# A change to a kernel

A Trainium2 kernel in raw Bass. Each change is traced through the code before it is run; then its result is given, and at the end why.

## The inputs

From the reference program:

~~~python
kernel_name = 'mk_adaln_attn_ffn_d1_seqx_r4_c9ca4f'
~~~

The reference program's inputs, by name, type and shape:

~~~text
x: float32 [4, 512, 512]
fside_BxSxS_0: float32 [4, 512, 512]
cond_512: float32 [4, 128]
L0_cond_w: float32 [512]
L0_cond_u: float32 [512]
L0_attn_ln1_g: float32 [512]
L0_attn_ln1_b: float32 [512]
L0_attn_ln2_g: float32 [512]
L0_attn_ln2_b: float32 [512]
L0_attn_tm_w: float32 [512]
L0_attn_tm_u: float32 [512]
L0_attn_tm_mu_r: float32 [512]
L0_attn_tm_mu_k: float32 [512]
L0_attn_tm_mu_v: float32 [512]
L0_attn_tm_Wr: float32 [512, 512]
L0_attn_tm_Wk: float32 [512, 512]
L0_attn_tm_Wv: float32 [512, 512]
L0_attn_tm_Wout: float32 [512, 512]
L0_attn_cm_mu_r: float32 [512]
L0_attn_cm_mu_k: float32 [512]
L0_attn_cm_Wr: float32 [512, 512]
L0_attn_cm_Wk: float32 [512, 512]
L0_attn_cm_Wv: float32 [512, 512]
L0_cond2_w: float32 [512]
L0_cond2_u: float32 [512]
L0_ffn_gate_w: float32 [32, 512]
L0_ffn_gate_bias: float32 [32]
L0_ffn_fc1_w: float32 [256, 512]
L0_ffn_fc2_w: float32 [512, 256]
L0_ffn_w1: float32 [32, 256, 256]
L0_ffn_w2: float32 [32, 256, 256]
L0_ffn_shared_up_w: float32 [1024, 512]
L0_ffn_shared_down_w: float32 [512, 1024]
~~~

## The kernel

This version passes the check below. Parts that the changes do not touch are left out, as marked.

~~~python
import math
from contextlib import ExitStack
import concourse.bass as bass
from concourse import mybir
F32 = mybir.dt.float32
ALU = mybir.AluOpType
ACT = mybir.ActivationFunctionType
AX = mybir.AxisListType
P = 128
VECTORS = ['cond_w', 'cond2_w', 'cond_u', 'cond2_u', 'tm_u', 'ln1_g', 'ln1_b', 'ln2_g', 'ln2_b',
           'mu_r', 'mu_k', 'mu_v', 'cm_mu_r', 'cm_mu_k']
SQUARES = ['Wr', 'Wk', 'Wv', 'Wout', 'cWr', 'cWk', 'cWv']
# ... lines 13 to 17 left out
class Steps:
    def __init__(self, eng, sem):
        self.eng, self.sem, self.base, self.n = eng, sem, 0, 0
    def did(self, instruction):
        instruction.then_inc(self.sem, 1)
        self.n += 1
    def wait(self):
        self.eng.wait_ge(self.sem, self.base + self.n)
    def rebase(self, base):
        self.base, self.n = base, 0
def build(nc, A):
    B, C, T = A['xT'].shape
    K = C // P
    E = A['gateT'].shape[1]
    LAT = A['fc1T'].shape[1]
    KL = LAT // P
    INTER = A['w1T'].shape[2]
    KI = INTER // P
    SH = A['upT'].shape[1]
# ... lines 37 to 39 left out
    G = 4
    EG = E // G
# ... lines 42 to 48 stand in the diff
    slots_in = nc.dram_tensor("slots_in", [SLOT_BLOCKS, P, ROW], F32).ap()
    sums = [nc.dram_tensor(f"sums{r}", [B * T + P, LAT], F32).ap() for r in range(RING)]
    xs_dram = nc.dram_tensor("xs_scratch", [B, C, T], F32).ap()
    ctx = ExitStack()
    with ctx:
        limit = 212800 // 4
        arena = ctx.enter_context(nc.sbuf_tensor("arena", [P, limit], F32))
        psum = ctx.enter_context(nc.psum_tensor("banks", [P, 8, 512], F32))
        top = [0]
        def place(*dims):
            n = math.prod(dims)
            at = top[0]
            top[0] += (n + 7) // 8 * 8
            assert top[0] <= limit, (top[0], limit)
            v = arena[:, at:at + n]
            if len(dims) == 1:
                return v
            names = 'abcd'[:len(dims)]
            return v.rearrange(f"p ({' '.join(names)}) -> p {' '.join(names)}",
                               **{c: d for c, d in zip(names, dims)})
        def sem(name):
# ... lines 70 to 74 left out
        out_scale = small[:, 4:8]
# ... lines 76 to 82 left out
        over_rest, floors, log_rest, bonus_b, caps = (place(2, K, B) for _ in range(5))
        ini = place(2, 2)
        MIXES = ['mu_r', 'mu_k', 'mu_v', 'cm_mu_r', 'cm_mu_k']
        mix_columns = place(3, len(MIXES), K)
# ... lines 87 to 89 left out
        W = {n: place(K, C) for n in SQUARES}
        H = place(K, T)
        MR, MK, MV = (place(K, T) for _ in range(3))
        NR, NK = (place(K, T) for _ in range(2))
        PROD = place(K, T)
        R2S = place(K, T)
        K2S = MK
# ... lines 97 to 115 stand in the diff
        EU, EUV = (place(2, T) for _ in range(2))
        F = place(2, 2, T)
        INV = place(T)
        Q2 = place(2, T)
# ... lines 120 to 126 stand in the diff
        STAT = psum[:, 5, :]
        def dcol_of(table, it):
            return table[:, it['w'], it['k'], bass.ds(it['b'], 1)]
# ... lines 130 to 149 stand in the diff
            selected ranked routed ident_ready slots_zeroed0 slots_zeroed1 sums_zeroed zero_ready scattered
            weighed up_mm up_relu up_ready down_mm down_evac w1_loaded w2_loaded
# ... lines 152 to 155 left out
        w_loaded = {n: sem("loaded_" + n) for n in SQUARES}
        xs_in = [sem(f"xs_in{b}") for b in range(B)]
        y_added = [sem(f"y_added{r}") for r in range(RING)]
        sums_loaded = [sem(f"sums_loaded{b}") for b in range(B)]
        def item(i, half, b, k, w, par):
            return dict(i=i, half=half, b=b, k=k, w=w, par=par, prev=None)
        first_items = [item(k, k // 2, 0, k, 0, k % 2) for k in range(K)]
        ORDER = [(1, 0)] + [(0, k) for k in range(K)] + [(1, k) for k in range(1, K)]
        def body_items(b):
            return [item(8 * b + j, 4 * b + j // 2, b - 1 if w else b + 1, k, w, j % 2)
                    for j, (w, k) in enumerate(ORDER)]
        second_items = [item(K + k, (K + k) // 2, 1, k, 0, k % 2) for k in range(K)]
        last_items = [item(8 * (B - 1) + j, 4 * (B - 1) + j // 2, B - 2 + j // K, j % K, 1, j % 2) for j in range(8)]
        def view(dram, b):
            return dram[b].rearrange("(k p) t -> p k t", p=P)
# ... lines 171 to 175 left out
        XS = place(B, K, T)
# ... lines 177 to 233 left out
        FC2 = place(KL, C)
        after = top[0]
# ... lines 236 to 244 left out
        def ld(sp, dst, name):
            return sp.dma_start(dst, A[name].rearrange("(k p) d -> p k d", p=P))
        def pair(dram, i):
            return dram[bass.ds(2 * i, 2)].rearrange("c p d -> p c d")
        def xg_load(sp, i, q, h):
            if not (isinstance(i, int) and i < 4):
                sp.wait_ge(S['t1_mm'], i - 3)
# ... lines 252 to 257 stand in the diff
                ld(sp, FG[:, :, 0:LAT], 'fc1T').then_inc(S['fg_loaded'], 16)
# ... lines 259 to 273 stand in the diff
            quarter = E // 4
# ... lines 275 to 300 left out
            for b in range(B):
                for m in range(K):
                    sp.wait_ge(S['out_ready'], 4 * b + m + 1)
# ... lines 304 to 311 stand in the diff
            pool.wait_ge(S['ident_ready'], 1)
# ... lines 313 to 326 left out
            for n in range(NT):
                if n % TT == 0:
                    pool.wait_ge(S['weighed'], n // TT + 1)
                for j in range(TOPK):
                    pool.indirect_dma_start(rows_in, bass.IndirectOffsetOnAxis(ap=POSU[:, n, j:j + 1], axis=0),
# ... lines 332 to 346 left out
        def fg_tiles(pe, tiles):
            for n in tiles:
# ... lines 349 to 351 left out
                if tt == 0:
                    pe.wait_ge(*((xs_in[b], 16) if b < B - 1 else (S['xs_ready'], 4 * B)))
                if n == 8:
                    pe.wait_ge(S['v2_evac'], 4 * B)
# ... lines 356 to 362 left out
        def logits(act, tiles):
            for n in tiles:
                act.wait_ge(S['fg_mm'], n + 1)
                act.activation(SC[:, n], bank(FG_BANK[n])[:, LAT:LAT + E], ACT.Copy).then_inc(S['logits_copied'], 1)
        def rows(dve, tiles):
            for n in tiles:
                dve.wait_ge(S['logits_copied'], n + 1)
                dve.tensor_copy(XLR[:, n, 0:LAT], bank(FG_BANK[n])[:, 0:LAT]).then_inc(S['rows_copied'], 1)
        def part2_pe(pe):
            def product(out, w, x, m, kt):
                for k in range(kt):
                    ins = pe.matmul(out, w[:, k, m * P:(m + 1) * P], x[k], start=(k == 0), stop=(k == kt - 1))
                return ins
            def shared(b, between=lambda: None, after=KS - 1):
# ... lines 377 to 380 left out
                for m in range(KS):
# ... lines 382 to 384 left out
                    product(bank(n % 3), UPW, [XS[:, b, k] for k in range(K)], m, K).then_inc(S['up_mm'], 1)
# ... lines 386 to 390 left out
                for m in range(K):
# ... lines 392 to 394 left out
                    product(bank(3 + n % 2), DOWNW, [HS[:, k] for k in range(KS)], m, KS).then_inc(S['down_mm'], 1)
# ... lines 396 to 477 left out
            def latent(b):
# ... lines 479 to 481 left out
                for k in range(KL):
                    for tt in range(TT):
                        ins = pe.transpose(bank(3 + 2 * (b % 2) + k)[:, tt * P:(tt + 1) * P],
                                           YR[:, b * TT + tt, k * P:(k + 1) * P], IDENT)
                    ins.then_inc(S['yT_mm'], 1)
            def fc2(b):
                pe.wait_ge(S['yT_ready'], KL * (b + 1))
                for m in range(K):
                    if b:
                        pe.wait_ge(S['out_ready'], 4 * (b - 1) + m + 1)
                    product(bank((7, 0, 1, 2)[m]), FC2, [YL[:, b % 2, k] for k in range(KL)], m, KL)\
# ... lines 493 to 495 left out
            for b in range(B):
                latent(b)
# ... lines 498 to 505 stand in the diff
                for m in range(KS):
# ... lines 507 to 510 left out
                    act.activation(HS[:, m], bank(n % 3), ACT.Relu).then_inc(S['up_relu'], 1)
# ... lines 512 to 518 left out
            def relu(i, q, h):
                act.wait_ge(S['m1_mm'], i + 1)
                if not (isinstance(i, int) and i < 2):
                    act.wait_ge(S['t2_mm'], i - 1)
                act.activation(HB[:, q % 2].rearrange("p c i -> p (c i)"), bank(2 + q % 2), ACT.Relu)\
                   .then_inc(S['h_relu'], 1)
            def hT(i, q, h):
                act.wait_ge(S['t2_mm'], i + 1)
                if not (isinstance(i, int) and i < 2):
                    act.wait_ge(S['m2_mm'], i - 1)
                act.activation(HTB[:, q % 2].rearrange("p c k s -> p (c k s)"), bank(4 + q % 2), ACT.Copy)\
# ... lines 530 to 537 left out
            def four(h, first, last):
                for q in range(4):
                    if not (last and q > 2):
# ... lines 541 to 551 left out
            for b in range(B):
                for k in range(KL):
# ... lines 554 to 556 left out
                    act.activation(YL[:, b % 2, k], bank(3 + 2 * (b % 2) + k), ACT.Copy).then_inc(S['yT_ready'], 1)
        def part2_dve(dve, step):
            def did(ins):
# ... lines 560 to 567 stand in the diff
            dve.memset(MANY, 1.0)
# ... lines 569 to 662 left out
            def xT(i, q, h):
# ... lines 664 to 666 left out
                dve.tensor_copy(XTB[:, q % 2].rearrange("p c k s -> p (c k s)"), bank(q % 2)).then_inc(S['xT_copied'], 1)
# ... lines 668 to 710 left out
            def out(b):
                for m in range(K):
                    dve.wait_ge(S['fc2_mm'], 4 * b + m + 1)
                    dve.tensor_tensor(XN[:, b, m], XN[:, b, m], bank((7, 0, 1, 2)[m]), ALU.add).then_inc(S['out_ready'], 1)
# ... lines 715 to 722 left out
        def down_tile(dve, b, m):
            n = K * b + m
            dve.wait_ge(S['down_mm'], n + 1)
            dve.tensor_tensor(XN[:, b, m], XN[:, b, m], bank(3 + n % 2), ALU.add).then_inc(S['down_evac'], 1)
        def down(dve, b):
            for m in range(K):
                down_tile(dve, b, m)
# ... lines 730 to 735 stand in the diff
                sp.sem_inc(S['sp_settled'], 1)
            def load_key(it):
                par = it['par']
                if not (isinstance(it['i'], int) and it['i'] < 2):
# ... lines 740 to 780 stand in the diff
                    sp.wait_ge(S['zero_ready'], 2)
# ... lines 782 to 788 left out
            def iteration(b, prev, nxt, items, following):
                for n, it in enumerate(items):
# ... lines 791 to 798 stand in the diff
                        zero_slots(2 * n)
# ... lines 800 to 825 stand in the diff
                load_key(it)
            for n in SQUARES[:3]:
                sp.dma_start(W[n], A[n].rearrange("(k p) d -> p k d", p=P)).then_inc(w_loaded[n], 16)
# ... lines 829 to 831 left out
            sp.dma_start(XF, view(A['xT'], 0)).then_inc(S['first_x_loaded'], 16)
            for n in SQUARES[3:]:
                sp.dma_start(W[n], A[n].rearrange("(k p) d -> p k d", p=P)).then_inc(w_loaded[n], 16)
            iteration(0, False, True, second_items, body_items(1)[0])
# ... lines 836 to 845 stand in the diff
            def mid(it):
# ... lines 847 to 856 left out
                pool.tensor_tensor(F[:, par, 0], F[:, par, 0], INV, ALU.mult).then_inc(S['scaled_by_inv'], 1)
            def gate_product(b, m):
                pool.wait_ge(S['k_evac'], 4 * b + m + 1)
                if m == 0 and not (isinstance(b, int) and b == 0):
                    pool.wait_ge(S['o_mm'], 4 * b)
                pool.tensor_tensor(PROD[:, m], SRt, SKt, ALU.mult).then_inc(S['gates_ready'], 1)
# ... lines 863 to 875 left out
            def add_x(b, m):
                if m == 0:
                    pool.wait_ge(S['z2_ready'], b + 1)
                    pool.wait_ge(S['xf_loaded'], 16 * (b + 1))
                whole = XN[:, bass.ds(b, 1), m].rearrange("p o t -> p (o t)")
                pool.tensor_tensor(whole, whole, XF[:, m], ALU.add).then_inc(S['x_summed'], 1)
# ... lines 882 to 894 left out
        def _(act):
# ... lines 896 to 902 left out
            act.activation(tf, bank(7)[:, 0:B], ACT.Sigmoid).then_inc(S['cond_ready'], 1)
# ... lines 904 to 915 left out
            def slot(it, nx):
                if nx is not None:
                    pre(nx)
                post(it)
            def gates(b, m):
                act.wait_ge(S['gates_ready'], 4 * b + m)
                act.wait_ge(S['r_mm'], 4 * b + m + 1)
                act.activation(SRt, bank(RKV[m % 2][0]), ACT.Sigmoid).then_inc(S['r_evac'], 1)
                act.wait_ge(S['k_mm'], 4 * b + m + 1)
                act.activation(SKt, bank(RKV[m % 2][1]), ACT.Sigmoid, bias=tmu[:, m:m + 1]).then_inc(S['k_evac'], 1)
            def square(which, b):
                act.wait_ge(S[f'z{which}_ready'], b + 1)
                if which == 2:
# ... lines 929 to 931 left out
                dst = MR if which == 1 else NR
                act.activation(dst, H, ACT.Square).then_inc(S[f'sq{which}_ready'], 1)
            def rsqrt(which, b):
                act.wait_ge(S[f'var{which}_done'], b + 1)
                if which == 2 and isinstance(b, int):
                    act.wait_ge(S['xs_ready'], 4 * b)
                step.did(act.activation(RS, STAT, ACT.Ln, bias=eps_col))
                step.wait()
                act.activation(RS, RS, ACT.Exp, scale=-0.5).then_inc(S[f'rs{which}_ready'], 1)
            act.wait_ge(S['mix_columns'], len(MIXES))
            act.wait_ge(S['shifts_ready'], 1)
            def own(which, b):
# ... lines 944 to 949 stand in the diff
                        act.activation(out[:, k], H[:, k], ACT.Identity, scale=column(MUG, name, k),
                                       bias=shift_b[:, which - 1, k:k + 1]).then_inc(S[f'own{which}_ready'], 1)
            def sig_first_x():
                act.wait_ge(S['first_x_loaded'], 16)
# ... lines 954 to 969 stand in the diff
            def sig_new(b):
                for m in range(K):
                    act.wait_ge(S['xnew_ready'], 4 * b + m + 1)
                    if m >= 2:
                        act.wait_ge(S['xs_ready'], 4 * b + m - 1)
                    act.activation((TMP, RS)[m % 2], XN[:, bass.ds(b, 1), m].rearrange("p o t -> p (o t)"), ACT.Sigmoid).then_inc(S['xnew_sig'], 1)
            def front(b):
                square(1, b)
                rsqrt(1, b)
# ... lines 979 to 981 left out
            def iteration(b, nxt):
                items = body_items(b) if nxt else last_items
                nexts = items[1:] + [body_items(b + 1)[0] if nxt else None]
                gates(b, 0)
# ... lines 986 to 1020 stand in the diff
            act.wait_ge(S['rest_ready'], 1)
# ... lines 1022 to 1026 left out
            for it, nx in zip(first_items, first_items[1:] + [second_items[0]]):
                slot(it, nx)
# ... lines 1029 to 1033 left out
            for n in range(K):
                if n in (1, 3):
                    gates(0, n // 2)
# ... lines 1037 to 1045 stand in the diff
            own(1, 1)
            base, one = step.n, 8 + 2
# ... lines 1048 to 1056 left out
            rsqrt(2, B - 1)
            logits(act, range(4, 6))
# ... lines 1059 to 1067 stand in the diff
        def _(dve):
            step = Steps(dve, S['dve_step'])
# ... lines 1070 to 1074 left out
            dve.tensor_scalar(tmu, vec[:, VECTORS.index('tm_u')], GATE_SHIFT, None, ALU.add)
            for n, name in enumerate(MIXES):
                mu, g, shift = (vec[:, VECTORS.index(v)] for v in
# ... lines 1078 to 1083 left out
            for n in range(2):
                ins = dve.tensor_copy(shift_b[:, n], vec[:, VECTORS.index(f'ln{n + 1}_b')])
            ins.then_inc(S['shifts_ready'], 1)
            dve.wait_ge(S['mix_columns'], len(MIXES))
            dve.wait_ge(S['cond_ready'], 1)
            dve.memset(ones, 1.0 / C).then_inc(S['ones_ready'], 1)
# ... lines 1090 to 1116 left out
            def xn(b, m):
                return XN[:, bass.ds(b, 1), m].rearrange("p o t -> p (o t)")
# ... lines 1119 to 1125 left out
            def fwd(it):
                i, par = it['i'], it['par']
                dve.wait_ge(S['keys_exp'], i + 1)
                if not (isinstance(i, int) and i < 2):
                    dve.wait_ge(S['fin_done'], i - 1)
# ... lines 1131 to 1154 left out
                   .then_inc(S['euv_ready'], 1)
# ... lines 1156 to 1167 stand in the diff
                dve.wait_ge(S['fwd_done'], it['i'] + 1)
# ... lines 1169 to 1174 stand in the diff
            def product(b, m):
                dve.wait_ge(S['gates_ready'], 4 * b + m + 1)
                dve.wait_ge(S['v_mm'], 4 * b + m + 1)
                dve.tensor_tensor(PROD[:, m], PROD[:, m], bank(RKV[m % 2][2]), ALU.mult).then_inc(S['v_evac'], 1)
            def y_stage(b, ks=range(K)):
                for k in ks:
# ... lines 1181 to 1187 stand in the diff
            def residual(b, m):
                dve.wait_ge(S['o_mm'], 4 * b + m + 1)
                dve.tensor_tensor(xn(b, m), xn(b, m), bank(O_BANK[m]), ALU.add).then_inc(S['o_evac'], 1)
            def center(which, b):
                dve.wait_ge(S[f'mean{which}_done'], b + 1)
                mean = psum[:, 5:6, :].to_broadcast([P, K, T])
                dve.tensor_tensor(H, xn_all(b), mean, ALU.subtract).then_inc(S[f'z{which}_ready'], 1)
            def normalise(which, b):
                dve.wait_ge(S[f'rs{which}_ready'], b + 1)
                step.did(dve.scalar_tensor_tensor(TMP, STAT, eps_col, RS, ALU.add, ALU.mult))
                step.wait()
                step.did(dve.tensor_tensor(TMP, TMP, RS, ALU.mult))
                step.wait()
                step.did(dve.scalar_tensor_tensor(RS, TMP, 3.0, RS, ALU.subtract, ALU.mult))
                step.wait()
                half = K // 2
                rs = RS.rearrange("p (o t) -> p o t", o=1).to_broadcast([P, half, T])
                for k in range(0, K, half):
                    dve.tensor_tensor(H[:, k:k + half], H[:, k:k + half], rs, ALU.mult)\
                       .then_inc(S[f'norm{which}_ready'], 1)
            def mixes(which, b, between=lambda n: None):
                names, outs = mixed(which)
                for n, (name, out) in enumerate(zip(names, outs)):
                    for k in range(K):
                        dve.wait_ge(S[f'own{which}_ready'], K * len(names) * b + K * n + k + 1)
                        ins = dve.scalar_tensor_tensor(out[:, k, 1:T], H[:, k, 0:T - 1], column(RESTG, name, k),
                                                       out[:, k, 1:T], ALU.mult, ALU.add)
                    first = FIRSTB[:, MIXES.index(name)].rearrange("p (k o) -> p k o", o=1)
                    ins = dve.tensor_tensor(out[:, :, 0:1], out[:, :, 0:1], first, ALU.add)
                    ins.then_inc(S[f'mix{which}_ready'], 1)
                    between(n)
# ... lines 1219 to 1240 stand in the diff
                    it['prev'] = items[n - 1] if n else None
                    it['next'] = items[n + 1] if n + 1 < len(items) else following
# ... lines 1243 to 1249 stand in the diff
                slot(items[1])
                product(b, 1)
                mixes(2, b - 1)
                product(b, 2)
                product(b, 3)
                slot(items[2])
# ... lines 1256 to 1287 stand in the diff
                slot(it)
            fin(first_items[-1])
            y_stage(0)
            center(1, 0)
            normalise(1, 0)
            mixes(1, 0)
            items = chain(second_items, body_items(1)[0])
            slot(items[0])
            product(0, 0)
            slot(items[1])
            slot(items[2])
            product(0, 1)
# ... lines 1300 to 1313 stand in the diff
                iteration(b, True)
# ... lines 1315 to 1319 left out
            mixes(2, B - 1)
            rows(dve, range(6, 8))
# ... lines 1322 to 1328 stand in the diff
            def product(out, w, x, m, kt, done):
                for k in range(kt):
                    ins = pe.matmul(out, w[:, k, m * P:(m + 1) * P], x[:, k], start=(k == 0), stop=(k == kt - 1))
                ins.then_inc(done, 1)
            pe.wait_ge(S['ones_ready'], 1)
            pe.wait_ge(S['params_loaded'], 32)
            pe.matmul(bank(7)[:, 0:B], ones, condT, start=True, stop=True).then_inc(S['cond_summed'], 1)
            pe.wait_ge(S['ones_ready'], 2)
            def xn(b):
                return XN[:, bass.ds(b, 1)].rearrange("p o k t -> p (o k) t")
            def mean(which, b):
                src = xn(b)
                if not isinstance(b, int):
                    pe.wait_ge(S['y_tile' if which == 1 else 'o_evac'], 4 * b + 4)
                for k in range(K):
                    if isinstance(b, int):
                        pe.wait_ge(S['y_tile' if which == 1 else 'o_evac'], 4 * b + k + 1)
                    ins = pe.matmul(STAT, ones, src[:, k], start=(k == 0), stop=(k == K - 1))
                ins.then_inc(S[f'mean{which}_done'], 1)
            def var(which, b):
                src = MR if which == 1 else NR
                pe.wait_ge(S[f'sq{which}_ready'], b + 1)
# ... lines 1351 to 1360 stand in the diff
                        pe.wait_ge(w_loaded[name], 16)
                    if m == 0:
                        pe.wait_ge(S['mix1_ready'], 3 * b + n + 1)
# ... lines 1364 to 1431 stand in the diff
            with pe.Fori(1, B - 1) as b:
                iteration(b, True, True)
            iteration(B - 1, True, False)
            mean(2, B - 1)
# ... lines 1436 to 1443 stand in the diff
def kernel(**inputs):
# ... lines 1445 to 1452 left out
    arrays = {
        'xT': f['x'].transpose(0, 2, 1), 'fT': f['fside_BxSxS_0'].transpose(0, 2, 1), 'condT': f['cond_512'].T,
        'vectors': np.concatenate([cols(n) for n in names], axis=1),
        'Wr': f['L0_attn_tm_Wr'].T, 'Wk': f['L0_attn_tm_Wk'].T, 'Wv': f['L0_attn_tm_Wv'].T,
        'Wout': f['L0_attn_tm_Wout'].T, 'cWr': f['L0_attn_cm_Wr'].T, 'cWk': f['L0_attn_cm_Wk'].T,
        'cWv': f['L0_attn_cm_Wv'].T, 'gateT': f['L0_ffn_gate_w'].T, 'bias': f['L0_ffn_gate_bias'],
# ... lines 1459 to 1464 left out
    aps = {n: nc.dram_tensor(n, a.shape, F32, kind="ExternalInput").ap() for n, a in arrays.items()}
# ... lines 1466 to 1470 left out
~~~

## The check

Each version is built for the chip and then run in the instruction-level simulator with its race detector on. The run must end, and the outputs must be finite and agree with the reference within bounds. A version can fail by a data race, a semaphore race, a deadlock, NaN or inf, wrong values, a read of memory that it has not written, or a refusal by the build. The simulator fills memory that was never written with NaN and refuses most reads of bytes that still belong to an earlier tile.

## Change 1, to the kernel above

~~~diff
--- before.py
+++ after.py
@@ -42,7 +42,6 @@
     TOPG, TOPK = 2, 8
     SLOT_BLOCKS = -(-((B * T * TOPK + E * (P - 1)) // P) // 4) * 4
     assert T == 512 and C == 512 and B == 4 and K == 4
-    q2_dram = nc.dram_tensor("q2_scratch", [B, C, T], F32).ap()
     ROW = LAT + 24
     AT_W, AT_POS, AT_TOKEN = LAT, LAT + TOPK, LAT + 2 * TOPK
     RING = 4
@@ -97,19 +96,22 @@
         vec = R2S[:, 0, 0:len(VECTORS) * K].rearrange("p (v k) -> p v k", k=K)
         SIGS = place(2, T)
         SRt, SKt = SIGS[:, 0], SIGS[:, 1]
-        XA = place(2, T)
+        XA = place(K, T)
         XF = place(K, T)
-        QF = place(2, T)
         RS, TMP = (place(T) for _ in range(2))
         decay, scratch32 = (TMP[:, n * 32:n * 32 + 2 * K * B].rearrange("p (w k b) -> p w k b", w=2, k=K) for n in range(2))
-        def q2_again(b, m):
-            return SIGS[:, m - 2] if isinstance(b, int) and b == B - 1 and m >= 2 else QF[:, m % 2]
-        def qf_loaded(b, m):
-            if isinstance(b, int) and b == B - 1 and m >= 2:
-                return S[f'last_q2_loaded{m}'], 16, 16
-            return S[f'qf_loaded{m % 2}'], 16, 16 * (2 * b + m // 2 + 1)
+        def side(b, m):
+            if isinstance(b, int) and b == B - 1:
+                return XA[:, 2 + m] if m < 2 else SIGS[:, m - 2]
+            if m < 2:
+                return Q2[:, m]
+            return XA[:, m - 2] if isinstance(b, int) and b == B - 2 else NK[:, m - 2]
+        def side_made(b, m):
+            if isinstance(b, int) and b >= B - 2:
+                return 8 * (B - 1) + K * (b - B + 2) + m + 1
+            return 8 * (b + 1) + ORDER.index((1, m)) + 1
         def xs_out(b, m):
-            return XS[:, b, m] if isinstance(b, int) and b == B - 1 else QF[:, m % 2]
+            return XS[:, b, m] if isinstance(b, int) and b == B - 1 else side(b, m)
         at_keys = top[0]
         KV = place(2, T)
         EK, EV = (place(T) for _ in range(2))
@@ -120,7 +122,11 @@
         ZROW = NR[:, 0, 0:ROW]
         ZEROS = 8
         RKV = ((0, 1, 2), (3, 4, 7))
-        R2_BANK, K2_BANK, V2_BANK, O_BANK = (3, 4, 7, 0), (1, 2, 3, 4), (7, 0, 1, 2), (3, 4, 7, 3)
+        O_BANK = (0, 1, 3, 4)
+        def mix_banks(b):
+            if isinstance(b, int) and b == B - 1:
+                return dict(k2=(3, 4, 0, 1), r2=(7, 2, 3, 4), v2=(0, 1, 7, 2))
+            return dict(k2=(0, 1, 3, 4), r2=(2, 7, 0, 1), v2=(3, 4, 2, 7))
         def V(name, k):
             return vec[:, VECTORS.index(name), k:k + 1]
         DECAY = psum[:, 6, 0:2 * K * B].rearrange("p (w k b) -> p w k b", w=2, k=K)
@@ -130,20 +136,20 @@
         def column(table, name, k):
             return table[:, MIXES.index(name), k:k + 1]
         def mixed(which):
-            return (MIXES[:3], (MR, MK, MV)) if which == 1 else (MIXES[3:], (NR, NK))
+            return (MIXES[:3], (MR, MK, MV)) if which == 1 else (MIXES[:2:-1], (NK, NR))
         def bank(n):
             return psum[:, n, :]
         S = {n: sem(n) for n in '''
             params_loaded ones_ready cond_summed cond_ready rest_ready log_exp columns_ready
             keys_clipped keys_exp bonus_exp ev_ready euv_ready fwd_done bwd_done den_ready num_ready inv_ready scaled_by_inv fin_done
             gates_ready
-            q2_stored0 q2_stored1 k_loaded0 k_loaded1
-            first_x_loaded xa_loaded0 xa_loaded1 sigx_ready y_tile
+            k_loaded0 k_loaded1
+            first_x_loaded xa_loaded sigx_ready y_tile
             z1_ready sq1_ready mean1_done var1_done rs1_ready norm1_ready own1_ready mix1_ready
             z2_ready sq2_ready mean2_done var2_done rs2_ready norm2_ready own2_ready mix2_ready mix_columns shifts_ready
             r_mm k_mm v_mm o_mm r2_mm k2_mm v2_mm
             r_evac k_evac v_evac o_evac r2_evac k2_evac k2_ready v2_evac
-            xf_loaded x_summed qf_loaded0 qf_loaded1 last_q2_loaded2 last_q2_loaded3
+            xf_loaded x_summed
             xnew_ready xnew_sig xs_ready xs_stored0 xs_stored1
             dve_step act_step sp_settled
             up_loaded down_loaded fg_loaded bias_loaded fg_mm logits_copied rows_copied sig_ready
@@ -252,6 +258,12 @@
                 sp.wait_ge(S['meta_ready'], i - 3)
                 sp.sem_inc(S['sp_settled'], 1)
             sp.dma_start(XGB[:, q], pair(slots_in, i)).then_inc(S[f'xg_loaded{q}'], 16)
+        def stored(b):
+            return 16 * (2 * b + 3)
+        def front_done(eng):
+            for q in range(2):
+                eng.wait_ge(S[f'xs_stored{q}'], stored(B - 2))
+            eng.wait_ge(S['xs_ready'], 4 * B)
         def part2_early_sp(sp, bs):
             if 0 in bs:
                 sp.wait_ge(S['v_mm'], 4 * B)
@@ -259,15 +271,14 @@
                 ld(sp, FG[:, :, LAT:], 'gateT').then_inc(S['fg_loaded'], 16)
                 sp.dma_start(BIAS, A['bias'].partition_broadcast(P)).then_inc(S['bias_loaded'], 16)
             for q in range(2):
-                sp.wait_ge(S[f'xs_stored{q}'], 16 * 2 * (bs[-1] + 1))
+                sp.wait_ge(S[f'xs_stored{q}'], stored(bs[-1]))
             for b in bs:
                 sp.dma_start(XS[:, b], view(xs_dram, b)).then_inc(xs_in[b], 16)
             if 0 not in bs:
                 sp.wait_ge(S['k2_mm'], 4 * B)
                 ld(sp, UPW, 'upT').then_inc(S['up_loaded'], 16)
         def part2_sp(sp):
-            sp.wait_ge(S['xs_stored0'], 16 * 2 * B)
-            sp.wait_ge(S['xs_stored1'], 16 * 2 * B)
+            front_done(sp)
             ld(sp, DOWNW, 'downT').then_inc(S['down_loaded'], 16)
             w1 = A['w1T'].rearrange("e (k p) i -> p e k i", p=P)
             w2 = A['w2T'].rearrange("e (k p) i -> p e k i", p=P)
@@ -304,8 +315,7 @@
                     sp.dma_start(view(A['out'], b)[:, m, :], XN[:, b, m]).then_inc(S['out_stored0'], 16)
             sp.wait_ge(S['out_stored0'], 16 * B * K)
         def part3_pool(pool):
-            pool.wait_ge(S['xs_stored0'], 16 * 2 * B)
-            pool.wait_ge(S['xs_stored1'], 16 * 2 * B)
+            front_done(pool)
             pool.wait_ge(S['v2_mm'], 4 * B)
             pool.memset(IDENT, 0.0)
             pool.memset(STRICT, 1.0).then_inc(S['ident_ready'], 1)
@@ -498,8 +508,7 @@
                 fc2(b)
         def part2_act(act, step):
             logits(act, range(8, NT))
-            act.wait_ge(S['xs_stored0'], 16 * 2 * B)
-            act.wait_ge(S['xs_stored1'], 16 * 2 * B)
+            front_done(act)
             act.wait_ge(S['logits_copied'], NT)
             act.activation(SC, SC, ACT.Sigmoid).then_inc(S['sig_ready'], 1)
             def shared(b):
@@ -560,8 +569,7 @@
                 step.did(ins)
                 step.wait()
             rows(dve, range(8, NT))
-            dve.wait_ge(S['xs_stored0'], 16 * 2 * B)
-            dve.wait_ge(S['xs_stored1'], 16 * 2 * B)
+            front_done(dve)
             dve.memset(XLR[:, :, LAT:ROW], 0.0)
             dve.memset(LOWER, 0.0)
             dve.memset(RM, 1.0)
@@ -730,6 +738,8 @@
         block = ctx.enter_context(nc.Block())
         @block.sync
         def _(sp):
+            for q in range(2):
+                sp.sem_inc(S[f'xs_stored{q}'], 16)
             sp.dma_start(vec, A['vectors'].rearrange("p (v k) -> p v k", k=K)).then_inc(S['params_loaded'], 16)
             sp.dma_start(condT, A['condT']).then_inc(S['params_loaded'], 16)
             def settle():
@@ -740,41 +750,20 @@
                     sp.wait_ge(S['euv_ready'], it['i'] - 1)
                 settle()
                 sp.dma_start(KV[:, par], view(A['fT'], it['b'])[:, it['k'], :]).then_inc(S[f'k_loaded{par}'], 16)
-            def store_q2(it):
-                ring = it['k'] % 2
-                sp.wait_ge(S['fin_done'], it['i'] + 1)
+            def load_x(b):
+                if not (isinstance(b, int) and b == 1):
+                    sp.wait_ge(S['y_tile'], 4 * b)
                 settle()
-                sp.dma_start(view(q2_dram, it['b'])[:, it['k'], :], Q2[:, ring]).then_inc(S[f'q2_stored{ring}'], 16)
-            def load_x(b, k):
-                if not (isinstance(b, int) and b == 1 and k < 2):
-                    sp.wait_ge(S['y_tile'], 4 * b + k - 1)
-                settle()
-                sp.dma_start(XA[:, k % 2], view(A['xT'], b)[:, k, :]).then_inc(S[f'xa_loaded{k % 2}'], 16)
+                sp.dma_start(XA, view(A['xT'], b)).then_inc(S['xa_loaded'], 16)
             def load_x_again(b):
                 sp.dma_start(XF, view(A['xT'], b)).then_inc(S['xf_loaded'], 16)
-            def load_final(b, m):
-                if m == 0:
-                    sp.wait_ge(S['q2_stored0'], 16 * (2 * b + 2))
-                    sp.wait_ge(S['q2_stored1'], 16 * (2 * b + 2))
-                    settle()
-                if isinstance(b, int) and b == B - 1 and m >= 2:
-                    sp.wait_ge(S['gates_ready'], 4 * B)
-                elif m >= 2:
-                    sp.wait_ge(S[f'xs_stored{m % 2}'], 16 * (2 * b + m // 2))
-                settle()
-                sp.dma_start(q2_again(b, m), view(q2_dram, b)[:, m, :]).then_inc(*qf_loaded(b, m)[:2])
             def store_xs(b, m):
                 sp.wait_ge(S['xs_ready'], 4 * b + m + 1)
                 settle()
-                sp.dma_start(view(xs_dram, b)[:, m, :], xs_out(b, m)).then_inc(S[f'xs_stored{m % 2}'], 16)
+                sp.dma_start(view(xs_dram, b)[:, m, :], side(b, m)).then_inc(S[f'xs_stored{m % 2}'], 16)
             def final(b):
                 for m in range(K):
                     store_xs(b, m)
-                    if m + 2 < K and not (isinstance(b, int) and b == B - 1):
-                        load_final(b, m + 2)
-                for q in range(2):
-                    sp.wait_ge(S[f'xs_stored{q}'], 16 * (2 * b + 2))
-                settle()
             def zero_slots(z):
                 per = SLOT_BLOCKS // ZEROS
                 if z == 0:
@@ -791,8 +780,6 @@
                     nx = items[n + 1] if n + 1 < len(items) else following
                     if nx is not None:
                         load_key(nx)
-                    if n and items[n - 1]['w']:
-                        store_q2(items[n - 1])
                     if prev and n == 0:
                         load_x_again(b - 1)
                     if not prev:
@@ -800,26 +787,11 @@
                         zero_slots(2 * n + 1)
                         zero_sums(n)
                     if nxt and n == 1:
-                        load_x(b + 1, 0)
-                        load_x(b + 1, 1)
-                    if nxt and prev and n == 5:
-                        load_x(b + 1, 2)
-                        load_x(b + 1, 3)
-                    if not nxt and n == K:
-                        load_final(b - 1, 0)
-                        load_final(b - 1, 1)
-                if prev:
-                    store_q2(items[-1])
-                else:
-                    load_x(b + 1, 2)
-                    load_x(b + 1, 3)
+                        load_x(b + 1)
                 if not nxt:
                     sp.wait_ge(S['x_summed'], K * (B - 1))
                     load_x_again(b)
                     part2_early_sp(sp, range(B - 2))
-                elif prev:
-                    load_final(b - 1, 0)
-                    load_final(b - 1, 1)
                 if prev:
                     final(b - 1)
             for it in first_items[:2]:
@@ -836,10 +808,7 @@
             with sp.Fori(1, B - 1) as b:
                 iteration(b, True, True, body_items(b), body_items(b + 1)[0])
             iteration(B - 1, True, False, last_items, None)
-            for m in range(K):
-                load_final(B - 1, m)
             part2_early_sp(sp, range(B - 2, B - 1))
-            final(B - 1)
             part2_sp(sp)
         @block.gpsimd
         def _(pool):
@@ -944,6 +913,9 @@
                 for n, (name, out) in enumerate(zip(*mixed(which))):
                     if name == 'mu_k' and not (isinstance(b, int) and b < 2):
                         act.wait_ge(S['v2_mm'], 4 * (b - 1))
+                    if name == 'cm_mu_k' and not (isinstance(b, int) and b == 0):
+                        for q in range(2):
+                            act.wait_ge(S[f'xs_stored{q}'], stored(b - 1 if not isinstance(b, int) else min(b - 1, B - 3)))
                     for k in range(K):
                         if n == 0 and k % 2 == 0:
                             act.wait_ge(S[f'norm{which}_ready'], 2 * b + k // 2 + 1)
@@ -954,16 +926,16 @@
                 for k in range(K):
                     ins = act.activation(XF[:, k], XF[:, k], ACT.Sigmoid)
                     ins.then_inc(S['sigx_ready'], 1)
-            def sig_x(b, ks=range(K)):
-                for k in ks:
-                    act.wait_ge(S[f'xa_loaded{k % 2}'], 16 * (2 * (b - 1) + k // 2 + 1))
-                    act.activation(XA[:, k % 2], XA[:, k % 2], ACT.Sigmoid).then_inc(S['sigx_ready'], 1)
+            def sig_x(b):
+                act.wait_ge(S['xa_loaded'], 16 * b)
+                for k in range(K):
+                    act.activation(XA[:, k], XA[:, k], ACT.Sigmoid).then_inc(S['sigx_ready'], 1)
             def receptance2(b, m):
                 act.wait_ge(S['r2_mm'], 4 * b + m + 1)
-                act.activation(R2S[:, m], bank(R2_BANK[m]), ACT.Sigmoid).then_inc(S['r2_evac'], 1)
+                act.activation(R2S[:, m], bank(mix_banks(b)['r2'][m]), ACT.Sigmoid).then_inc(S['r2_evac'], 1)
             def key2(b, m):
                 act.wait_ge(S['k2_mm'], 4 * b + m + 1)
-                act.activation(K2S[:, m], bank(K2_BANK[m]), ACT.Relu).then_inc(S['k2_evac'], 1)
+                act.activation(K2S[:, m], bank(mix_banks(b)['k2'][m]), ACT.Relu).then_inc(S['k2_evac'], 1)
                 if m % 2:
                     act.wait_ge(S['k2_evac'], 4 * b + m + 1)
                     act.activation(K2S[:, m - 1:m + 1], K2S[:, m - 1:m + 1], ACT.Square).then_inc(S['k2_ready'], 1)
@@ -986,35 +958,34 @@
                 square(2, b - 1)
                 ln_exp()
                 slot(items[0], nexts[0])
+                rsqrt(2, b - 1)
                 gates(b, 1)
                 ln_exp()
-                rsqrt(2, b - 1)
                 own(2, b - 1)
                 slot(items[1], nexts[1])
                 gates(b, 2)
                 gates(b, 3)
                 if nxt:
-                    sig_x(b + 1, (0, 1))
+                    sig_x(b + 1)
                 ln_exp()
                 slot(items[2], nexts[2])
+                key2(b - 1, 0)
+                key2(b - 1, 1)
                 slot(items[3], nexts[3])
+                key2(b - 1, 2)
+                key2(b - 1, 3)
                 slot(items[4], nexts[4])
                 for m in range(K):
                     receptance2(b - 1, m)
-                if nxt:
-                    sig_x(b + 1, (2, 3))
-                key2(b - 1, 0)
-                key2(b - 1, 1)
                 ln_exp()
                 slot(items[5], nexts[5])
-                key2(b - 1, 2)
-                key2(b - 1, 3)
                 if nxt:
                     square(1, b + 1)
                 slot(items[6], nexts[6])
+                if nxt:
+                    rsqrt(1, b + 1)
                 slot(items[7], nexts[7])
                 if nxt:
-                    rsqrt(1, b + 1)
                     own(1, b + 1)
                 sig_new(b - 1)
             ln_exp()
@@ -1037,9 +1008,8 @@
                     ln_exp()
                 slot(items[n], items[n + 1])
             gates(0, 2)
-            sig_x(1, (0, 1))
             gates(0, 3)
-            sig_x(1, (2, 3))
+            sig_x(1)
             ln_exp()
             square(1, 1)
             rsqrt(1, 1)
@@ -1059,9 +1029,9 @@
             own(2, B - 1)
             logits(act, range(6, 8))
             for m in range(K):
+                key2(B - 1, m)
+            for m in range(K):
                 receptance2(B - 1, m)
-            for m in range(K):
-                key2(B - 1, m)
             sig_new(B - 1)
             part2_act(act, step)
         @block.vector
@@ -1156,12 +1126,20 @@
             def fin(it):
                 i, k, par = it['i'], it['k'], it['par']
                 dve.wait_ge(S['scaled_by_inv'], i + 1)
-                if it['w'] and (k >= 2 or isinstance(it['b'], int) and it['b'] == B - 1):
-                    dve.wait_ge(S[f'q2_stored{k % 2}'], 16 * (2 * it['b'] + k // 2))
-                dst = Q2[:, k % 2] if it['w'] else xn(it['b'], k)
+                last = isinstance(it['b'], int)
+                if it['w'] and not last:
+                    dve.wait_ge(S[f'xs_stored{k % 2}'], stored(it['b'] - 1))
+                    if k >= 2:
+                        dve.wait_ge(S['k2_mm'], 4 * it['b'] + 4)
+                if it['w'] and last:
+                    if it['b'] == B - 2 and k < 2:
+                        dve.wait_ge(S[f'xs_stored{k % 2}'], stored(B - 3))
+                    if it['b'] == B - 1 and k == 2:
+                        dve.wait_ge(S['gates_ready'], 4 * B)
+                dst = side(it['b'], k) if it['w'] else xn(it['b'], k)
                 dve.scalar_tensor_tensor(dst, F[:, par, 1], 2.0, F[:, par, 0], ALU.subtract, ALU.mult)\
                    .then_inc(S['fin_done'], 1)
-            def slot(it):
+            def slot(it, between=lambda: None):
                 fwd(it)
                 if it['next'] is not None:
                     clip(it['next'])
@@ -1169,6 +1147,7 @@
                 back(it, 1).then_inc(S['bwd_done'], 1)
                 if it['prev'] is not None:
                     fin(it['prev'])
+                between()
                 back(it, 0)
                 bonus_den(it)
                 bonus_num(it)
@@ -1181,7 +1160,7 @@
                     dve.wait_ge(S['sigx_ready'], 4 * b + k + 1)
                     if k == 0:
                         dve.wait_ge(S['fin_done'], K if isinstance(b, int) and b == 0 else 8 * b - 3)
-                    sig = XF[:, k] if isinstance(b, int) and b == 0 else XA[:, k % 2]
+                    sig = XF[:, k] if isinstance(b, int) and b == 0 else XA[:, k]
                     ins = dve.scalar_tensor_tensor(xn(b, k), sig, out_scale[:, bass.ds(b, 1)], xn(b, k),
                                                    ALU.mult, ALU.mult)
                     ins.then_inc(S['y_tile'], 1)
@@ -1219,22 +1198,21 @@
             def final_a(b, m):
                 dve.wait_ge(S['v2_mm'], 4 * b + m + 1)
                 dve.wait_ge(S['r2_evac'], 4 * b + m + 1)
-                dve.tensor_tensor(R2S[:, m], R2S[:, m], bank(V2_BANK[m]), ALU.mult).then_inc(S['v2_evac'], 1)
+                dve.tensor_tensor(R2S[:, m], R2S[:, m], bank(mix_banks(b)['v2'][m]), ALU.mult).then_inc(S['v2_evac'], 1)
             def x_new(b, m):
                 dve.wait_ge(S['x_summed'], 4 * b + m + 1)
                 dve.wait_ge(S['v2_evac'], 4 * b + m + 1)
                 dve.tensor_tensor(xn(b, m), xn(b, m), R2S[:, m], ALU.add).then_inc(S['xnew_ready'], 1)
             def x_side(b, m):
                 dve.wait_ge(S['xnew_sig'], 4 * b + m + 1)
-                sem, _, value = qf_loaded(b, m)
-                dve.wait_ge(sem, value)
-                dve.scalar_tensor_tensor(xs_out(b, m), (TMP, RS)[m % 2], out_scale[:, bass.ds(b, 1)], q2_again(b, m),
+                dve.wait_ge(S['fin_done'], side_made(b, m))
+                dve.scalar_tensor_tensor(xs_out(b, m), (TMP, RS)[m % 2], out_scale[:, bass.ds(b, 1)], side(b, m),
                                          ALU.mult, ALU.mult).then_inc(S['xs_ready'], 1)
             def x_new_all(b):
                 for m in range(K):
                     x_new(b, m)
-            def x_sides(b, ms):
-                for m in ms:
+            def x_sides(b):
+                for m in range(K):
                     x_side(b, m)
             def chain(items, following):
                 for n, it in enumerate(items):
@@ -1243,7 +1221,6 @@
                 return items
             def iteration(b, nxt):
                 items = chain(body_items(b) if nxt else last_items, body_items(b + 1)[0] if nxt else None)
-                center(2, b - 1)
                 slot(items[0])
                 product(b, 0)
                 normalise(2, b - 1)
@@ -1256,32 +1233,31 @@
                 slot(items[3])
                 slot(items[4])
                 if nxt:
-                    fin(items[4])
-                    items[5]['prev'] = None
-                    y_stage(b + 1)
-                slot(items[5])
-                if nxt:
+                    slot(items[5], lambda: y_stage(b + 1))
                     center(1, b + 1)
+                else:
+                    slot(items[5])
                 slot(items[6])
+                final_a(b - 1, 0)
+                final_a(b - 1, 1)
                 slot(items[7])
                 if nxt:
                     normalise(1, b + 1)
                 fin(items[7])
-                for m in range(K):
-                    final_a(b - 1, m)
+                final_a(b - 1, 2)
+                final_a(b - 1, 3)
+                residual(b, 0)
+                residual(b, 1)
                 if nxt:
-                    mixes(1, b + 1, between=lambda n: residual(b, n) if n < 2 else None)
+                    mixes(1, b + 1, between=lambda n: residual(b, n + 2) if n < 2 else None)
                 else:
-                    residual(b, 0)
-                    residual(b, 1)
-                residual(b, 2)
-                residual(b, 3)
+                    residual(b, 2)
+                    residual(b, 3)
                 x_new_all(b - 1)
-                x_sides(b - 1, (0, 1))
+                center(2, b)
                 if not nxt:
-                    center(2, b)
                     rows(dve, range(0, 4))
-                x_sides(b - 1, (2, 3))
+                x_sides(b - 1)
             chain(first_items, second_items[0])
             clip(first_items[0])
             for it in first_items:
@@ -1300,14 +1276,14 @@
             slot(items[3])
             fin(items[3])
             product(0, 2)
-            y_stage(1, (0, 1))
             product(0, 3)
-            y_stage(1, (2, 3))
+            y_stage(1)
             center(1, 1)
             normalise(1, 1)
-            mixes(1, 1, between=lambda n: residual(0, n) if n < 2 else None)
-            residual(0, 2)
-            residual(0, 3)
+            residual(0, 0)
+            residual(0, 1)
+            mixes(1, 1, between=lambda n: residual(0, n + 2) if n < 2 else None)
+            center(2, 0)
             base, one = step.n, 8 * 2 + 2 * 3
             with dve.Fori(1, B - 1) as b:
                 step.rebase(base + one * (b - 1))
@@ -1322,7 +1298,7 @@
             for m in range(K):
                 final_a(B - 1, m)
             x_new_all(B - 1)
-            x_sides(B - 1, range(K))
+            x_sides(B - 1)
             part2_dve(dve, step)
         @block.tensor
         def _(pe):
@@ -1351,10 +1327,10 @@
                 for k in range(K):
                     ins = pe.matmul(STAT, ones, src[:, k], start=(k == 0), stop=(k == K - 1))
                 ins.then_inc(S[f'var{which}_done'], 1)
-            def rkv(b, m):
+            def rkv(b, m, between=lambda: None):
                 later = not (isinstance(b, int) and b == 0)
-                if later and m == 1:
-                    pe.wait_ge(S['o_evac'], 4 * b)
+                if later and m < 2:
+                    pe.wait_ge(S['o_evac'], 4 * b - 2 if m == 0 else 4 * b)
                 for n, (name, src, done, evac) in enumerate((('Wr', MR, 'r_mm', 'r_evac'), ('Wk', MK, 'k_mm', 'k_evac'),
                                                              ('Wv', MV, 'v_mm', 'v_evac'))):
                     if isinstance(b, int) and b == 0 and m == 0:
@@ -1364,68 +1340,71 @@
                     if later or m > 1:
                         pe.wait_ge(S[evac], 4 * b + m - 1)
                     product(bank(RKV[m % 2][n]), W[name], src, m, K, S[done])
-            def o_proj(b):
+                    if n == 1:
+                        between()
+            def o_proj(b, between=lambda: None):
                 pe.wait_ge(S['v_evac'], 4 * b + 4)
                 if isinstance(b, int) and b == 0:
                     pe.wait_ge(w_loaded['Wout'], 16)
                 for m in range(K):
                     if not (isinstance(b, int) and b == 0):
                         if m < 2:
-                            pe.wait_ge(S['k2_evac'], 4 * b + m - 1)
+                            pe.wait_ge(S['r2_evac'], 4 * b - 1 + m)
                         else:
-                            pe.wait_ge(S['v2_evac'], 4 * b + (-3 if m == 2 else 0))
-                    if m == 3:
-                        pe.wait_ge(S['o_evac'], 4 * b + 1)
+                            pe.wait_ge(S['v2_evac'], 4 * b - 5 + m)
                     product(bank(O_BANK[m]), W['Wout'], PROD, m, K, S['o_mm'])
-            def r2(b):
+                    if m == 1:
+                        between()
+            def k2(b):
+                last = isinstance(b, int) and b == B - 1
                 pe.wait_ge(S['mix2_ready'], 2 * b + 1)
-                if not (isinstance(b, int) and b == B - 1):
-                    pe.wait_ge(S['r_evac'], 4 * b + 8)
-                    pe.wait_ge(S['k_evac'], 4 * b + 8)
                 if isinstance(b, int) and b == 0:
                     for n in ('cWr', 'cWk', 'cWv'):
                         pe.wait_ge(w_loaded[n], 16)
                 for m in range(K):
-                    if m == 2 and not (isinstance(b, int) and b == B - 1):
-                        pe.wait_ge(S['v_evac'], 4 * b + 8)
-                    if m == 3 and isinstance(b, int) and b == B - 1:
+                    if last and m == 2:
                         pe.wait_ge(S['rows_copied'], 8)
                         pe.wait_ge(S['logits_copied'], 8)
-                    product(bank(R2_BANK[m]), W['cWr'], NR, m, K, S['r2_mm'])
-            def k2(b):
+                    if not last:
+                        pe.wait_ge(S['k_evac'], 4 * b + (7 if m < 2 else 8))
+                    product(bank(mix_banks(b)['k2'][m]), W['cWk'], NK, m, K, S['k2_mm'])
+            def r2(b):
                 pe.wait_ge(S['mix2_ready'], 2 * b + 2)
                 for m in range(K):
                     if m >= 2:
-                        pe.wait_ge(S['r2_evac'], 4 * b + m - 1)
-                    product(bank(K2_BANK[m]), W['cWk'], NK, m, K, S['k2_mm'])
+                        pe.wait_ge(S['k2_evac'], 4 * b + m - 1)
+                    elif not (isinstance(b, int) and b == B - 1):
+                        pe.wait_ge(S['v_evac'], 4 * b + 7 + m)
+                    product(bank(mix_banks(b)['r2'][m]), W['cWr'], NR, m, K, S['r2_mm'])
             def v2(b, m):
                 if m == 0:
                     pe.wait_ge(S['k2_ready'], 2 * b + 2)
-                    pe.wait_ge(S['r2_evac'], 4 * b + 4)
-                product(bank(V2_BANK[m]), W['cWv'], K2S, m, K, S['v2_mm'])
+                if m >= 2:
+                    pe.wait_ge(S['r2_evac'], 4 * b + m - 1)
+                product(bank(mix_banks(b)['v2'][m]), W['cWv'], K2S, m, K, S['v2_mm'])
             def iteration(b, prev, nxt):
                 rkv(b, 0)
                 if prev:
                     mean(2, b - 1)
-                rkv(b, 1)
-                if prev:
-                    var(2, b - 1)
+                    rkv(b, 1, lambda: var(2, b - 1))
+                else:
+                    rkv(b, 1)
                 rkv(b, 2)
                 rkv(b, 3)
                 if prev:
+                    k2(b - 1)
                     r2(b - 1)
-                    k2(b - 1)
+                    v2(b - 1, 0)
+                    v2(b - 1, 1)
                 if nxt:
                     mean(1, b + 1)
                 if prev:
-                    v2(b - 1, 0)
-                    v2(b - 1, 1)
-                if nxt:
-                    var(1, b + 1)
-                if prev:
                     v2(b - 1, 2)
                     v2(b - 1, 3)
-                o_proj(b)
+                if nxt:
+                    o_proj(b, lambda: var(1, b + 1))
+                else:
+                    o_proj(b)
             mean(1, 0)
             var(1, 0)
             iteration(0, False, True)
@@ -1436,8 +1415,8 @@
             fg_tiles(pe, range(0, 4))
             var(2, B - 1)
             fg_tiles(pe, range(4, 8))
+            k2(B - 1)
             r2(B - 1)
-            k2(B - 1)
             for m in range(K):
                 v2(B - 1, m)
             part2_pe(pe)
~~~

### Trace

1. The hunks in order:
 - `q2_dram` goes.
 - `XA` grows from 2 to 4 rows and `QF` (2 rows) goes, so the space is level. `side` and `side_made` are new.
 - The bank tables become `O_BANK` and `mix_banks(b)`. `mixed(2)` now gives NK before NR.
 - Semaphores q2_stored, qf_loaded, last_q2_loaded and xa_loaded0/1 go; `xa_loaded` arrives.
 - `stored(b)` and `front_done` replace the xs_stored waits.
 - SP: a starting +16 on each xs_stored, a whole-batch `load_x`, no `store_q2`, no `load_final`, no `final(B - 1)`.
 - ACT: the NK guard in `own`, a single `sig_x`, key2 before receptance2, `rsqrt(2)` earlier.
 - DVE: `fin` guards and destination, `slot` with `between`, `center(2, b)` at the end of an iteration, `x_sides` in one piece after `rows`.
 - PE: k2 before r2, new waits, `var` placed inside `rkv` and `o_proj`.

2. Is the count in `stored` right? The start gives 16, and each batch gives two stores per parity, 32. After b=0 the value is 48 = 16*(0+3); after b=1 it is 80; after b=2 it is 112. `stored(-1)` is 16, which `sp.sem_inc` supplies. The waits always ask for a batch's full total. The next batch's stores need `xs_ready` from DVE, which follows a `fin` that waited for the total, so the increments of two batches do not mix. `front_done` asks for 112 and `xs_ready` 16; batch 3 is never stored, since `xs_out(3, m)` is XS. The count agrees.

3. Does `side_made` match `fin_done`? For b=0, m=0..3 it gives 9, 14, 15, 16; the items (1,m) have i = 8, 13, 14, 15. For b=1 it gives 17, 22, 23, 24. For b=2 it gives 25 to 28 and for b=3 29 to 32, matching `last_items`, i = 24..31. It does.

4. Are the side rows free when `fin` writes? With a loop variable, rows 2 and 3 go to NK[0], NK[1] after `k2_mm >= 4*it['b'] + 4`, so all NK readers are done. The next NK writer is `own(2)`, behind `stored(b - 1)`; for b=3, `min(2, 1)` gives `stored(1)`, enough because batch 2 uses XA. In the last iteration XA[0:2] is written after `center(1, 3)`, whose wait for `mean1_done` stands behind PE's wait for `y_tile` 16 from `y_stage(3)`, and no `load_x` follows. SIGS is written after `gates_ready` 16, when the last gate product has read it. These close.

5. PSUM in the loop: k2 takes 0, 1, 3, 4. Waiting for `k_evac` 4b+7 means that gates m=2 of the next batch have been read out of banks 0 and 1 (r before k on ACT); 4b+8 covers 3 and 4. r2 takes 2 and 7 after `v_evac` 4b+7 and 4b+8, then 0 and 1 after `k2_evac` 4b+1 and 4b+2. v2 takes 3 and 4 after `k2_ready`, then 2 and 7 after `r2_evac` 4b+1 and 4b+2. o_proj takes 0 and 1 after `r2_evac` 4b-1 and 4b, and 3 and 4 after `v2_evac` 4b-3 and 4b-2. The Trainium skill's PSUM page wants two engines kept off one bank by semaphores; each pair here has one.

6. RS: `center(2, b)` now precedes `x_sides(b - 1)`, so `z2_ready` no longer says that RS is free. With a loop variable `rsqrt(2, b)` has no `xs_ready` wait. On ACT it follows `slot(items[0], ...)`, whose `post` presumably takes a result that DVE makes after `x_sides`; the body of `post` is left out, so this stays open. The integer trips wait on `xs_ready` directly.

7. `center(2, b)` at the end of DVE's trip b needs `mean2_done` b+1, from PE's trip b+1. In trip b=1, PE needs for `rkv(2, 0)`: `o_evac` 6 (residuals (1,0) and (1,1), already issued), `mix1_ready` 7, 8 and 9 (issued), and r/k/v evacs 7 (early in the trip). `mean(2, 1)` needs `o_evac` 8, also issued. No cycle in the loop. ACT's `sig_new(0)` m=2 waits for `xs_ready` 1, which DVE makes after this center; PE's way there does not pass through `sig_new`.

8. The last iteration, b=3. DVE's tail is now:
 `x_new_all(b - 1)`
 `center(2, b)`
 `if not nxt: rows(dve, range(0, 4))`
 `x_sides(b - 1)`.
 Formerly `x_sides(b - 1, (0, 1))` stood ahead of both. Who needs `x_side(2, 0)` early? ACT's iteration ends with `sig_new(2)`: m=0 and m=1 wait for `xnew_ready` 9 and 10. At m=2 comes `act.wait_ge(S['xs_ready'], 4 * b + m - 1)` = 9. Batches 0 and 1 give only 8, so 9 comes from `x_side(2, 0)`.

9. What does DVE need to reach `x_side(2, 0)`? `center(2, 3)` needs `mean(2, B - 1)`, which PE issues after its last iteration; its `o_evac` 16 comes from residuals already done, so it passes. Then `rows` does `dve.wait_ge(S['logits_copied'], n + 1)` with n=0, so 1. Only `logits(act, ...)` raises `logits_copied`.

10. Can ACT have run logits for tiles 0..3 before `sig_new(2)`? That call is in left-out lines around the last iteration. ACT's iteration body is fully printed and contains none. The call cannot usefully stand before ACT's `iteration(B - 1, ...)` either: logits wait for `fg_mm` 1, PE issues `fg_tiles(pe, range(0, 4))` after its own last iteration, and that one needs ACT's `gates(3, m)` evacuations. So wherever the call stands outside the iteration, there is a cycle. After it, ACT sits at `xs_ready` 9, DVE at `logits_copied` 1, and `logits(0)` is behind ACT's wait. ACT's queue is in order, so nothing passes it. In the old order `x_sides(2, (0, 1))` gave 9 and 10, enough for m=2 and m=3, before `rows`.

11. Remaining places. SP in the last trip sits in `final(2)` waiting for `xs_ready` 9 as well, and cannot help. PE stops later for want of logits or of batch 2's XS. `mean(1)`/`var(1)` between v2 and o_proj reach STAT after `mix2_ready`, so the older statistic has been read.

12. The cycle in steps 8 to 10 rests on printed waits and is certain on every schedule: `sig_new(2)` m=2 needs `x_side(2, 0)`, which is behind `rows(0..3)`, which needs `logits` from ACT, behind `sig_new(2)`. The RS question of step 6 is only possible, and probably closed by `post`. The forecast is that the run stops in the last iteration with ACT, DVE and SP waiting for ever.

Verdict before the run: it deadlocks (chance of passing: 4 in 100).

### Result

The version failed with a data race.

~~~text
RaceCondition: Single-core race (core 0)
READ(arena) without proper synchronization with prior op WRITE(arena) which is DVE instruction #153, but this READ is only synchronized with DVE instructions through #152.
Prior Instruction I-3329 : DVE TensorScalarPtr wait:S[scaled_by_inv]>=8 out=[dt.float32@arena_set+4024:[[53200, 128], [1, 512]]] in=[dt.float32@arena_set+51128:[[53200, 128], [1, 512]], 2, dt.float32@arena_set+50616:[[53200, 128], [1, 512]]] op0=AluOpType.subtract reverse0=False op1=AluOpType.mult reverse1=False apply_transpose=False is_tensor_scalar_addr=False is_scalar_tensor_tensor=True is_tensor_tensor_scan=False negate_second_output=False  update:S[fin_done]++1
Current Instruction I-3344 : DVE TensorScalarPtr wait:S[sigx_ready]>=8 out=[dt.float32@arena_set+4024:[[53200, 128], [1, 512]]] in=[dt.float32@arena_set+41912:[[53200, 128], [1, 512]], dt.float32@arena_set+141:[[53200, 128], [1, 1]], dt.float32@arena_set+4024:[[53200, 128], [1, 512]]] op0=AluOpType.mult reverse0=False op1=AluOpType.mult reverse1=False apply_transpose=False is_tensor_scalar_addr=False is_scalar_tensor_tensor=True is_tensor_tensor_scan=False negate_second_output=False  update:S[y_tile]++1
~~~

## Trying a fix

DVE reads `xn(1, 3)` in `y_stage(1)` (current, `sigx_ready` 8) unordered after `fin(items[3])` wrote it (prior, `scaled_by_inv` 8, item i=7). `y_stage` waits for `fin_done` 8*1-3 = 5, but the integer batches need K*(b+1) = 8. Formerly the second pair's `load_x` waited for `y_tile` 5, DVE work after that fin; the change's whole-batch `load_x(1)` lost this order. Correcting the count covers every k, without delaying the load. The loop's 8*b-3 is right. Two further orders need mending. Step 8's cycle is real: moving `x_sides(2)` ahead of `rows(0..3)` breaks it. SP's `k2_mm` 16 before loading UPW formerly implied that r2 was done; with k2 first, `r2_mm` 16 restores that, likely needed depending on the left-out placement.

~~~diff
--- before.py
+++ after.py
@@ -276,5 +276,5 @@
                 sp.dma_start(XS[:, b], view(xs_dram, b)).then_inc(xs_in[b], 16)
             if 0 not in bs:
-                sp.wait_ge(S['k2_mm'], 4 * B)
+                sp.wait_ge(S['r2_mm'], 4 * B)
                 ld(sp, UPW, 'upT').then_inc(S['up_loaded'], 16)
         def part2_sp(sp):
@@ -1160,5 +1160,5 @@
                     dve.wait_ge(S['sigx_ready'], 4 * b + k + 1)
                     if k == 0:
-                        dve.wait_ge(S['fin_done'], K if isinstance(b, int) and b == 0 else 8 * b - 3)
+                        dve.wait_ge(S['fin_done'], K * (b + 1) if isinstance(b, int) else 8 * b - 3)
                     sig = XF[:, k] if isinstance(b, int) and b == 0 else XA[:, k]
                     ins = dve.scalar_tensor_tensor(xn(b, k), sig, out_scale[:, bass.ds(b, 1)], xn(b, k),
@@ -1256,7 +1256,7 @@
                 x_new_all(b - 1)
                 center(2, b)
+                x_sides(b - 1)
                 if not nxt:
                     rows(dve, range(0, 4))
-                x_sides(b - 1)
             chain(first_items, second_items[0])
             clip(first_items[0])
~~~

All eight fins are issued before `y_stage(1)`, so waiting for 8 orders its reads and cannot block. `x_sides(2)` needs only `sig_new(2)`, which now gets `xs_ready` 9 and 10 before `rows` waits for logits. `r2_mm` 16 comes from PE without the UPW load. No count or space changes. The remaining risk is a hidden alias or a missing order around RS, the side rows or the last trip's banks, parts of which rest on left-out lines. Chance of passing: 72 in 100.

The patched version passed the check.

The pass confirms that the three edits suffice together; none was tested alone, and nothing was run on a chip. The patch cures the race and keeps the whole-batch load. `rows(0..3)` now also waits behind `xnew_sig` 12, and the UPW load no longer overlaps r2; that edit guesses at left-out placement. For k=3 the old load waited for `y_tile` 6. "needs only `sig_new(2)`" is false: `x_side` also waits for `fin_done`, up to 28, already reached. "No count or space changes" holds for the increments only: the wait of `y_stage(1)` on `fin_done` rises from 5 to 8.

## Why change 1 failed

The rule, from the message, is that DVE program order alone does not order a read after a write. Formerly a DVE count later than this `fin` came back through SP's load and ACT's sigmoid. The Trainium skill's VectorE page agrees in principle, but measured that one intervening DVE op removes the stale read. Here two `product` and three `y_stage` instructions intervene, so by that measurement only the checker objects.

The trace in hindsight. Step 1 omitted the hunk that merges `y_stage(1, (0, 1))` and `y_stage(1, (2, 3))` into `y_stage(1)`, and no step recounted `y_stage`. Step 3 checked `fin_done` for the side rows only. The removed line `sp.wait_ge(S['y_tile'], 4 * b + k - 1)` and the new condition `not (isinstance(b, int) and b == 1)`, which drops the wait for b=1, are both printed.

The cycle of steps 8 to 10 holds on the printed lines: `xs_ready` 9 stands behind `rows`, and `logits` behind `sig_new(2)`. No run showed it, since the failing run met the race in the prologue and the patched version has `x_sides(b - 1)` before `rows`. Step 12 put the cycle first because the earlier race was missed. Step 11 misplaces the statistics: `mean(1, b + 1)` stands between `v2(b - 1, 1)` and `v2(b - 1, 2)`, and `var(1, b + 1)` inside `o_proj`, after m=1; both still follow the wait on `mix2_ready`.

Step 1 noted that PE now runs k2 before r2, but no step rechecked SP's wait before the `UPW` load: `k2_mm` 16 no longer says that r2 of the last batch has finished its reads. What `UPW` lies on is in left-out lines, so whether the old wait would have raced is not shown.

To carry over. When a change drops or merges loads and their waits, check in the peeled trips as well as the loop which accesses, same-engine write-then-read pairs among them, those waits ordered, by putting each trip's number into the waits that remain.
